# Token mixing, causal attention and top-6 of 64 experts layer

A Trainium2 kernel in raw Bass, and a series of changes to it. Each change is traced through the code, then its result is given.

The kernel mixes four token groups per image, then for 16 images of 128 tokens runs a norm, causal attention, a second norm, a shared expert and routing. `image_loop` pipelines these images on all engines: the vector engine does the norms and routing, the tensor engine the matmuls, and Pool masks keys and scatters each token's `row` six times into `slots_dram`. Tables made from the expert counts then drive `tile_loop` over NT = 160 tiles: SP loads expert weights into `wring` and rows into `xring`, and Pool adds each result into one of four `acc_dram` buffers. Parity buffers and rings are reused, and counting semaphores such as `scattered`, `xn_transposed`, `xt_in` and `added` order their reuse.

## The inputs

The reference program's inputs, by name, type and shape:

~~~text
x: float32 [16, 4, 128, 256]
L0_tok_w1: float32 [32, 128]
L0_tok_b1: float32 [32]
L0_tok_w2: float32 [512, 32]
L0_tok_b2: float32 [512]
L0_attn_W_qkv: float32 [768, 256]
L0_attn_b_qkv: float32 [768]
L0_attn_W_o: float32 [256, 256]
L0_attn_b_o: float32 [256]
L0_ffn_gate_w: float32 [64, 256]
L0_ffn_gate_bias: float32 [64]
L0_ffn_eg_w: float32 [64, 128, 256]
L0_ffn_eu_w: float32 [64, 128, 256]
L0_ffn_ed_w: float32 [64, 256, 128]
L0_ffn_sg_w: float32 [256, 256]
L0_ffn_su_w: float32 [256, 256]
L0_ffn_sd_w: float32 [256, 256]
~~~

## The kernel

This version passes the check below. Parts that the changes do not touch are left out, as marked.

~~~python
import concourse.bass as bass
from concourse import mybir
from contextlib import ExitStack
F32 = mybir.dt.float32
BF16 = mybir.dt.bfloat16
I32 = mybir.dt.int32
ALU = mybir.AluOpType
ACT = mybir.ActivationFunctionType
AX = mybir.AxisListType.X
P = 128
NB = 16
NG = 4
D = 256
KT = D // P
TOKENS = NB * P
HID = 32
HEADS, HD = 16, 16
GH = 4
NGRP = HEADS // GH
E, INTER, TOPK = 64, 128, 6
EG, TOPG = 8, 4
EPS = 1e-5
BIG = 3.0e38
NEG = -1.0e30
REGION = TOKENS + P
SLOTS = E * REGION
ROW = D + 2 * TOPK + 1
W_AT, S_AT, ID_AT = D, D + TOPK, D + 2 * TOPK
NTILES = (TOKENS * TOPK - E) // P + E
U = 8
NT = -(-NTILES // U) * U
RING = 8
NACC = 4
WCOLS = KT * 2 * INTER + D
_at = 0
C_AT = {}
# ... lines 37 to 40 left out
C_COLS = _at
def wait(eng, sem, n):
    if not isinstance(n, int) or n > 0:
        eng.wait_ge(sem, n)
def build(nc, x, w1t, b1, w2t, b2, wqkv, bqk, bv, wo, bo, gate, gbias, sgu, sd, wexp, const, out):
    ds = bass.ds
    slots_dram = nc.dram_tensor("slot_rows", (SLOTS + P, ROW), F32, kind="Internal").ap()
    acc_dram = [nc.dram_tensor(f"acc{a}", (TOKENS + P, D), F32, kind="Internal").ap() for a in range(NACC)]
    with ExitStack() as ctx:
        def sb(name, shape, dt=F32):
            return ctx.enter_context(nc.sbuf_tensor(name, shape, dt))
        def psum(name):
            return ctx.enter_context(nc.psum_tensor(name, [P, 512], F32))
        def sem(name):
            return ctx.enter_context(nc.semaphore(name))
        const_sb = sb("const_sb", [P, C_COLS])
        def c(name, rows=P):
            at, n = C_AT[name]
            return const_sb[0:rows, at:at + n]
# ... lines 60 to 128 left out
        key8 = sb("key8", [P, 8])
        wraw = sb("wraw", [P, TOPK])
        wjunk = sb("wjunk", [P, TOPK, E])
        slot_ix = sb("slot_ix", [P, 2, TOPK], I32)
        sth = sb("sth", [P, D])
        sga = sb("sga", [P, D])
        sh = sb("sh", [P, D])
        sht = sb("sht", [P, KT, P])
        acc_sb = sb("acc_sb", [P, 2, D])
        cnt_i = sb("cnt_i", [E, 2], I32)
        nt_f = sb("nt_f", [E, 3])
        nt_b = sb("nt_b", [E, 1], BF16)
        cum = sb("cum", [E, 1])
        past = sb("past", [E, NT])
        pad_ix = sb("pad_ix", [1, E], I32)
        tab = sb("tab", [1, 4, NT])
        tabf = sb("tabf", [1, 4, NT + 1])
        tab_i = sb("tab_i", [1, 4, NT], I32)
        rank_i = sb("rank_i", [1, NT], I32)
        myslot = sb("myslot", [P, NT])
        flat = x_sb[:].rearrange("p b g d -> p (b g d)")
        wring = flat[:, 0:RING * WCOLS].rearrange("p (r n) -> p r n", r=RING)
        xring = flat[:, RING * WCOLS:RING * WCOLS + U * ROW].rearrange("p (r n) -> p r n", r=U)
        xt = sb("xt", [P, 2, KT, P])
        silu = sb("silu", [P, 2, INTER])
        hm = sb("hm", [P, 2, INTER])
        ht = sb("ht", [P, 2, P])
        wtile = sb("wtile", [P, NACC, 1])
        wtj = sb("wtj", [P, NACC, TOPK])
        y = sb("y", [P, NACC, D])
        ps = [psum(f"ps{i}") for i in range(8)]
        psS, psT, psO, psA, psX, psC = ps[0:2], ps[2:4], ps[4], ps[5], ps[6], ps[7]
        s = {}
        def S(name):
            if name not in s:
                s[name] = sem(name)
            return s[name]
        weights_in = [S(f"weights_in{i}") for i in range(15)]
        const_in = S("const_in")
        x_in = [S(f"x_in{i}") for i in range(4)]
        for name in ("consts_ready", "zeros_ready", "sum_act", "sum_dve", "tok_chain", "tok_hid", "tok_tanh", "tok_h",
# ... lines 170 to 173 left out
                     "pv_done", "ot_ready", "ot_turned", "c2_chain", "o_ready", "o_transposed", "ont_ready",
                     "proj_done", "c5_chain", "x2_ready", "x2_transposed", "x2t_ready", "gate_done", "gu_done",
                     "gate_tanh", "gu_tanh", "sh_chain", "sh_ready", "sh_transposed", "sht_ready", "shared_done",
                     "acc0_ready", "g_chain", "sel_ready", "pos_done", "key_read", "d_chain", "row_ready",
                     "t_chain", "t_count", "t_cum", "t_past", "t_rows", "t_rowf", "t_bcast", "tab_ready",
                     "pad_ready", "myslot_ready",
                     "xt_done", "xt_ready", "up_done", "silu_done", "h_ready", "h_turned", "ht_ready",
                     "down_done", "wt_done", "y_ready", "fin_ready"):
            S(name)
        scattered = [S(f"scattered{i}") for i in range(2)]
        acc0_in = [S(f"acc0_in{i}") for i in range(2)]
        acc_zero = S("acc_zero")
        padded = S("padded")
        w_in = [S(f"w_in{q}") for q in range(U)]
        xt_in = [S(f"xt_in{q}") for q in range(U)]
        added = [S(f"added{a}") for a in range(NACC)]
        fin_in = [S(f"fin_in{i}") for i in range(2)]
        fin_out = [S(f"fin_out{i}") for i in range(2)]
        CH = 4 * D
        NCH = TOKENS * D // P // CH
        fin_sb = flat.rearrange("p (i a n) -> p i a n", a=NACC, n=CH)
        block = ctx.enter_context(nc.Block())
        def image_loop(eng, step, first, last):
            for b in range(first, 2):
                step(b, b % 2)
            with eng.Fori(1, 7) as i:
                for par in range(2):
                    step(2 * i + par, par)
            for b in range(14, last + 1):
                step(b, b % 2)
        def has(b, lo=0, hi=NB - 1):
            return not isinstance(b, int) or lo <= b <= hi
        def tile_loop(eng, step, first, last):
            for t in range(first, U):
                step(0, t, t)
            with eng.Fori(1, NT // U - 1) as i:
                for q in range(U):
                    step(i, q, U * i + q)
            for t in range(NT - U, last + 1):
                step(NT // U - 1, t - (NT - U), t)
        @block.sync
        def _(sp):
            sp.dma_start(const_sb[:], const).then_inc(const_in, 16)
            sp.dma_start(w1_sb[:], w1t).then_inc(weights_in[0], 16)
            sp.dma_start(b1_sb[:], b1).then_inc(weights_in[1], 16)
            for j in range(4):
                sp.dma_start(x_sb[:, 4 * j:4 * j + 4, :, :].rearrange("p b g d -> p (b g) d"),
                             x[4 * j:4 * j + 4].rearrange("b g c d -> c (b g) d")).then_inc(x_in[j], 16)
            sp.dma_start(w2_sb[:], w2t).then_inc(weights_in[2], 16)
            sp.dma_start(b2_sb[:], b2).then_inc(weights_in[3], 16)
# ... lines 224 to 231 left out
            sp.dma_start(sd_sb[:], sd).then_inc(weights_in[12], 16)
            sp.wait_ge(const_in, 16)
            sp.wait_ge(S("zeros_ready"), 1)
            for a in range(NACC):
# ... lines 236 to 239 left out
                sp.dma_start(acc_dram[a][TOKENS:TOKENS + P, :], zeros[:, 0:D]).then_inc(acc_zero, 16)
            sp.dma_start(slots_dram[SLOTS:SLOTS + P, :], c("pad")).then_inc(acc_zero, 16)
            def store_acc0(b, par):
                d = b - 2
                if has(d):
                    sp.wait_ge(S("acc0_ready"), d + 1)
                    sp.dma_start(acc_dram[0][ds(d * P, P), :], acc_sb[:, par, :]).then_inc(acc0_in[par], 16)
            image_loop(sp, store_acc0, 0, NB + 1)
            sp.wait_ge(S("pad_ready"), 1)
            with sp.Fori(0, E) as e:
                at = sp.value_load(pad_ix[0:1, ds(e, 1)], min_val=0, max_val=SLOTS - P)
                sp.dma_start(slots_dram[ds(at, P), :], c("pad")).then_inc(padded, 16)
            sp.wait_ge(padded, 16 * E)
            sp.wait_ge(acc_zero, 16 * (NACC * 5 - 4 + 1))
            for par in range(2):
                sp.wait_ge(scattered[par], 16 * TOPK * NB // 2)
                sp.wait_ge(acc0_in[par], 16 * NB // 2)
            sp.wait_ge(S("tab_ready"), 4)
            def load_tile(i, q, t):
                wait(sp, S("down_done"), t - RING + 1)
                ex = sp.value_load(tab_i[0:1, 1, ds(t, 1)], min_val=0, max_val=E - 1)
                slot = sp.value_load(tab_i[0:1, 2, ds(t, 1)], min_val=0, max_val=RING - 1)
                fresh = sp.value_load(tab_i[0:1, 3, ds(t, 1)], min_val=0, max_val=1)
                sp.dma_start(wring[:, ds(slot, 1), :], wexp[ds(ex, 1)].rearrange("a p d -> p a d"),
                             cond=fresh).then_inc(w_in[q], 16)
                wait(sp, added[q % NACC], 16 * ((U * i + q - q % NACC) // NACC - 1) if isinstance(i, int)
                     else 16 * (2 * i + q // NACC - 1))
                at = sp.value_load(tab_i[0:1, 0, ds(t, 1)], min_val=0, max_val=SLOTS)
                sp.dma_start(xring[:, q, :], slots_dram[ds(at, P), :]).then_inc(xt_in[q], 16)
            tile_loop(sp, load_tile, 0, NT - 1)
            for a in range(NACC):
                sp.wait_ge(added[a], 16 * (NT // NACC))
            for j in range(NCH):
                for a in range(NACC):
                    sp.dma_start(fin_sb[:, j, a, :], acc_dram[a][j * 4 * P:(j + 1) * 4 * P, :].rearrange(
                        "(p n) d -> p (n d)", p=P)).then_inc(fin_in[j % 2], 16)
                if j:
# ... lines 277 to 283 left out
                sp.wait_ge(fin_out[k], 16 * NCH // 2)
        @block.gpsimd
        def _(pool):
            nc.gpsimd.memset(zeros[:], 0.0).then_inc(S("zeros_ready"), 1)
            pool.wait_ge(const_in, 16)
            def step(b, par):
                d, a = b - 2, b + 1
                if has(d):
                    pool.wait_ge(S("row_ready"), d + 1)
                    pool.sem_inc(S("pool_step"), 1)
                    for k in range(TOPK):
                        nc.gpsimd.indirect_dma_start(
                            out=slots_dram, out_offset=bass.IndirectOffsetOnAxis(ap=slot_ix[:, par, k:k + 1], axis=0),
                            in_=row[:, par, :], in_offset=None).then_inc(scattered[par], 16)
                if has(a):
                    q = 1 - par
                    pool.wait_ge(S("qk_ready"), 4 * a + 4)
                    wait(pool, S("scores_done"), NGRP * (a - 1))
                    for m in range(2):
                        nc.gpsimd.tensor_tensor(
                            kmask[:, q, 8 * m:8 * m + 8, :],
                            kt[:, q, m, :].unsqueeze(1).to_broadcast([P, 8, P]),
                            c("head").unsqueeze(2).to_broadcast([P, 8, P]), ALU.mult).then_inc(S("kmask_ready"), 1)
            image_loop(pool, step, -1, NB + 1)
            def add_tile(i, q, t):
                a = q % NACC
                turn = 2 * i + q // NACC
                pool.wait_ge(S("y_ready"), t + 1)
                wait(pool, added[a], 16 * turn)
                pool.sem_inc(S("pool_step"), 1)
                nc.gpsimd.indirect_dma_start(
                    out=acc_dram[a],
                    out_offset=bass.IndirectOffsetOnAxis(ap=xring[:, q, ID_AT:ID_AT + 1].bitcast(I32), axis=0),
                    in_=y[:, a, :], in_offset=None, compute_op=ALU.add).then_inc(added[a], 16)
            tile_loop(pool, add_tile, 0, NT - 1)
        @block.scalar
        def _(act):
            for j in range(4):
                act.wait_ge(x_in[j], 16)
# ... lines 323 to 333 left out
            def step(b, par):
                a, cc, d = b + 1, b - 1, b - 2
                q = 1 - par
                def exp(g):
                    n, sp = NGRP * b + g, g % 2
                    act.wait_ge(S("shift_done"), n + 1)
                    wait(act, S("prob_transposed"), n - 1)
                    nc.scalar.activation(prob[:, sp], sdif[:, sp], ACT.Exp, scale=HD ** -0.5).then_inc(
                        S("exp_done"), 1)
                def turn(g):
                    n, sp = NGRP * b + g, g % 2
                    act.wait_ge(S("prob_transposed"), n + 1)
                    wait(act, S("pv_done"), n - 1)
                    nc.scalar.copy(probt[:, sp].rearrange("p a k -> p (a k)"), psT[sp][:]).then_inc(
                        S("probt_ready"), 1)
# ... lines 349 to 358 left out
                if has(a):
                    act.wait_ge(S("xn_transposed"), a + 1)
                    wait(act, S("v_done"), a - 1)
                    nc.scalar.copy(xnt[:, q].rearrange("p a k -> p (a k)"), psA[:, 0:D]).then_inc(S("xnt_ready"), 1)
# ... lines 363 to 415 left out
        def _(dve):
            tok = [0]
            def link(ins, chain, base, count):
                count[0] += 1
                ins.then_inc(S(chain), 1)
                dve.wait_ge(S(chain), base + count[0])
            def start(chain):
                dve.sem_clear(S(chain))
                return [0]
            dve.wait_ge(const_in, 16)
            nc.vector.tensor_copy(ident_b[:], ident)
            for g in range(GH):
# ... lines 428 to 459 left out
            link(nc.vector.scalar_tensor_tensor(
                out=wtok[:], in0=psA[:, 0:NG * NB].rearrange("p (g b) -> p b g", g=NG), scalar=0.5,
                in1=b2_sb[:].unsqueeze(1).to_broadcast([P, NB, NG]), op0=ALU.mult, op1=ALU.add),
                "tok_chain", 0, tok)
            link(nc.vector.tensor_reduce(wsm[:, 0, :], wtok[:], axis=AX, op=ALU.max), "tok_chain", 0, tok)
            nc.vector.tensor_tensor(wshift[:], wtok[:], wsm[:, 0, :].unsqueeze(2).to_broadcast([P, NB, NG]),
                                    ALU.subtract).then_inc(S("tok_shift"), 1)
            dve.wait_ge(S("tok_exp"), 1)
            link(nc.vector.tensor_reduce(wsm[:, 1, :], wexpd[:], axis=AX, op=ALU.add), "tok_chain", 0, tok)
            link(nc.vector.reciprocal(wsm[:, 2, :], wsm[:, 1, :]), "tok_chain", 0, tok)
            link(nc.vector.tensor_tensor(wtok[:], wexpd[:], wsm[:, 2, :].unsqueeze(2).to_broadcast([P, NB, NG]),
                                         ALU.mult), "tok_chain", 0, tok)
            def norm(free, src, dst, st, mv, rs, chain, base, n, done):
                link(nc.vector.bn_stats(st[:], src), chain, base, n)
                link(nc.vector.bn_aggr(mv[:], st[:]), chain, base, n)
                v, y, r, z = rs[:, 0:1], rs[:, 1:2], rs[:, 2:3], rs[:, 3:4]
                link(nc.vector.tensor_scalar(v, mv[:, 1:2], EPS, None, ALU.add), chain, base, n)
                link(nc.vector.tensor_single_scalar(z.bitcast(I32), v.bitcast(I32), 1, ALU.arith_shift_right),
                     chain, base, n)
                link(nc.vector.tensor_scalar(y.bitcast(I32), z.bitcast(I32), -1.0, float(0x5F3759DF), ALU.mult,
                                             ALU.add), chain, base, n)
                link(nc.vector.scalar_tensor_tensor(out=r, in0=y, scalar=v, in1=y, op0=ALU.mult, op1=ALU.mult),
                     chain, base, n)
                link(nc.vector.tensor_scalar(z, r, 0.375, -1.25, ALU.mult, ALU.add), chain, base, n)
                link(nc.vector.tensor_tensor(z, z, r, ALU.mult), chain, base, n)
                link(nc.vector.scalar_tensor_tensor(out=y, in0=z, scalar=1.875, in1=y, op0=ALU.add, op1=ALU.mult),
                     chain, base, n)
                link(nc.vector.scalar_tensor_tensor(out=r, in0=y, scalar=v, in1=y, op0=ALU.mult, op1=ALU.mult),
                     chain, base, n)
                link(nc.vector.tensor_scalar(z, r, -0.5, 1.5, ALU.mult, ALU.add), chain, base, n)
                link(nc.vector.tensor_tensor(y, y, z, ALU.mult), chain, base, n)
                free()
                nc.vector.tensor_scalar(dst, src, mv[:, 0:1], y, ALU.subtract, ALU.mult).then_inc(
                    S(done), 1)
            def mix_norm(a, q):
                n, base = start("a_chain"), 0
                hb = h_all[:, ds(a, 1), :].rearrange("p a d -> p (a d)")
                def xg(g):
                    return x_sb[:, ds(a, 1), g, :].rearrange("p a d -> p (a d)")
                def wg(g):
                    return wtok[:, ds(a, 1), g:g + 1].rearrange("p a d -> p (a d)")
                link(nc.vector.tensor_scalar(hb, xg(0), wg(0), None, ALU.mult), "a_chain", base, n)
                for g in range(1, NG):
                    link(nc.vector.scalar_tensor_tensor(out=hb, in0=xg(g), scalar=wg(g), in1=hb, op0=ALU.mult,
                                                        op1=ALU.add), "a_chain", base, n)
                norm(lambda: wait(dve, S("xn_transposed"), a - 1), hb, xn[:, q, :], st1, mv1, rs1, "a_chain", base, n, "ln1_done")
            def softmax_shift(b, g):
                n, sp = NGRP * b + g, g % 2
                s3 = psS[sp][:].rearrange("p (a k) -> p a k", a=GH)
                dve.wait_ge(S("scores_done"), n + 1)
                nc.vector.tensor_reduce(smax[:, sp, :], s3, axis=AX, op=ALU.max).then_inc(S("max_done"), 1)
                dve.wait_ge(S("max_done"), n + 1)
                wait(dve, S("exp_done"), n - 1)
                nc.vector.tensor_tensor(sdif[:, sp], s3, smax[:, sp, :].unsqueeze(2).to_broadcast([P, GH, P]),
                                        ALU.subtract).then_inc(S("shift_done"), 1)
            def v_evac(a, q):
                dve.wait_ge(S("v_done"), a + 1)
                wait(dve, S("pv_done"), NGRP * (a - 1))
                nc.vector.tensor_tensor(vaug[:, q, :, 0:HD], psA[:, 0:D].rearrange("p (h d) -> p h d", d=HD),
                                        bv_sb[:].rearrange("p (h d) -> p h d", d=HD), ALU.add).then_inc(
                    S("v_ready"), 1)
            def normalise(cc):
                o3 = psX[:].rearrange("p (h d) -> p h d", d=2 * HD)
                dve.wait_ge(S("ot_turned"), cc + 1)
                nc.vector.reciprocal(rden[:], o3[:, :, HD:HD + 1].rearrange("p h o -> p (h o)")).then_inc(
                    S("c2_chain"), 1)
                dve.wait_ge(S("c2_chain"), cc + 1)
                wait(dve, S("o_transposed"), cc)
                nc.vector.tensor_tensor(o_sb[:].rearrange("p (h d) -> p h d", d=HD), o3[:, :, 0:HD],
                                        rden[:].unsqueeze(2).to_broadcast([P, HEADS, HD]), ALU.mult).then_inc(
                    S("o_ready"), 1)
            def residual_norm(cc, q):
                n, base = start("c5_chain"), 0
                hb = h_all[:, ds(cc, 1), :].rearrange("p a d -> p (a d)")
                dve.wait_ge(S("proj_done"), cc + 1)
                link(nc.vector.tensor_tensor(proj[:], psC[:, D:2 * D], bo_sb[:], ALU.add), "c5_chain", base, n)
                link(nc.vector.tensor_tensor(hb, hb, proj[:], ALU.add), "c5_chain", base, n)
                norm(lambda: wait(dve, scattered[q], 8 * TOPK * (cc - q)), hb, row[:, q, 0:D], st2, mv2, rs2, "c5_chain", base, n, "x2_ready")
            def shared_act(cc):
                dve.wait_ge(S("gu_tanh"), cc + 1)
                nc.vector.scalar_tensor_tensor(out=sga[:], in0=sth[:], scalar=1.0, in1=psC[:, 0:D], op0=ALU.add,
                                               op1=ALU.mult).then_inc(S("sh_chain"), 1)
                dve.wait_ge(S("sh_chain"), cc + 1)
                wait(dve, S("sh_transposed"), cc)
                nc.vector.scalar_tensor_tensor(out=sh[:], in0=sga[:], scalar=0.5, in1=psC[:, D:2 * D],
                                               op0=ALU.mult, op1=ALU.mult).then_inc(S("sh_ready"), 1)
            def route(cc, q):
                n, base = start("g_chain"), 0
                def lk(ins):
                    link(ins, "g_chain", base, n)
                dve.wait_ge(S("gate_tanh"), cc + 1)
                lk(nc.vector.scalar_tensor_tensor(out=score[:], in0=gth[:], scalar=0.5, in1=gbias_half[:],
                                                  op0=ALU.mult, op1=ALU.add))
                lk(nc.vector.tensor_reduce(gmx[:, 0:EG], score[:].rearrange("p (g e) -> p g e", g=EG), axis=AX,
                                           op=ALU.max))
                lk(nc.vector.max(gmx8[:], gmx[:]))
                lk(nc.vector.match_replace(gmr[:], gmx8[:], gmx[:], -BIG))
                lk(nc.vector.tensor_scalar(gsel[:], gmr[:, 0:EG], -BIG, None, ALU.is_equal))
                mk = masked[:, q, :]
                lk(nc.vector.tensor_tensor(mk[:, 0:E].rearrange("p (g e) -> p g e", g=EG),
# ... lines 560 to 567 left out
                nc.vector.tensor_copy(row[:, q, ID_AT:ID_AT + 1].bitcast(I32),
                                      c("ids")[:, ds(cc, 1)].bitcast(I32)).then_inc(S("sel_ready"), 1)
            def place(d, q):
                n, base = start("d_chain"), 0
                def lk(ins):
                    link(ins, "d_chain", base, n)
# ... lines 574 to 587 left out
            def acc0(d, q):
                dve.wait_ge(S("shared_done"), d + 1)
                wait(dve, acc0_in[q], 8 * (d - q))
                nc.vector.tensor_tensor(acc_sb[:, q, :], psC[:, D:2 * D],
                                        h_all[:, ds(d, 1), :].rearrange("p a d -> p (a d)"), ALU.add).then_inc(
                    S("acc0_ready"), 1)
            dve.wait_ge(weights_in[6], 16)
            dve.wait_ge(weights_in[8], 16)
            mix_norm(0, 0)
            def step(b, par):
                q = 1 - par
                if has(b):
                    softmax_shift(b, 0)
                if has(b - 2):
                    place(b - 2, par)
                if has(b):
                    softmax_shift(b, 1)
                if has(b - 2):
                    acc0(b - 2, par)
                if has(b - 1):
                    normalise(b - 1)
                if has(b):
                    softmax_shift(b, 2)
                if has(b + 1):
                    v_evac(b + 1, q)
                if has(b - 1):
                    residual_norm(b - 1, q)
                if has(b):
                    softmax_shift(b, 3)
                if has(b + 2):
                    mix_norm(b + 2, par)
                if has(b - 1):
                    shared_act(b - 1)
                    route(b - 1, q)
            image_loop(dve, step, -1, NB + 1)
            tn = [0]
            def lt(ins):
                link(ins, "t_chain", 0, tn)
            dve.wait_ge(S("t_count"), 1)
            lt(nc.vector.tensor_scalar(cnt_i[:, 0:1], psX[0:E, 0:1], float(P - 1), None, ALU.add))
            lt(nc.vector.tensor_single_scalar(cnt_i[:, 1:2], cnt_i[:, 0:1], 7, ALU.arith_shift_right))
            lt(nc.vector.tensor_copy(nt_f[:, 1:2], cnt_i[:, 1:2]))
            nc.vector.tensor_scalar(nt_f[:, 2:3], nt_f[:, 1:2], 0.0, None, ALU.is_gt)
            lt(nc.vector.scalar_tensor_tensor(out=tab[:, 0, 0:E], in0=psX[0:1, E:2 * E], scalar=-1.0,
                                              in1=c("ebase", 1), op0=ALU.add, op1=ALU.add))
            nc.vector.tensor_copy(pad_ix[:], tab[:, 0, 0:E]).then_inc(S("pad_ready"), 1)
            nc.vector.tensor_copy(nt_b[:], nt_f[:, 1:2]).then_inc(S("t_rows"), 1)
            dve.wait_ge(S("t_cum"), 1)
            lt(nc.vector.tensor_copy(cum[:], psX[0:E, 0:1]))
            nc.vector.tensor_scalar(past[:], c("tile", E), cum[:, 0:1], None, ALU.is_ge).then_inc(S("t_rows"), 1)
            dve.wait_ge(S("t_past"), 1)
            ex, before, rank = (psX[0:1, k * NT:(k + 1) * NT] for k in range(3))
            lt(nc.vector.tensor_tensor(tab[:, 1, :], c("tile", 1), before, ALU.subtract))
            lt(nc.vector.tensor_scalar(tab[:, 1, :], tab[:, 1, :], float(P), None, ALU.mult))
            lt(nc.vector.scalar_tensor_tensor(out=tab[:, 2, :], in0=ex, scalar=float(REGION), in1=tab[:, 1, :],
                                              op0=ALU.mult, op1=ALU.add))
            nc.vector.tensor_scalar(tab[:, 3, :], tab[:, 2, :], float(SLOTS), None, ALU.min).then_inc(
                S("t_rowf"), 1)
            dve.wait_ge(S("t_rowf"), 1)
            nc.vector.tensor_copy(tab_i[:, 0, :], tab[:, 3, :]).then_inc(S("tab_ready"), 1)
            nc.vector.tensor_scalar(tab_i[:, 1, :], ex, float(E - 1), None, ALU.min).then_inc(S("tab_ready"), 1)
            lt(nc.vector.tensor_copy(rank_i[:], rank))
            lt(nc.vector.tensor_copy(tabf[:, 2, 1:NT + 1], rank))
            nc.vector.tensor_single_scalar(tab_i[:, 2, :], rank_i[:], RING - 1, ALU.bitwise_and).then_inc(
                S("tab_ready"), 1)
            nc.vector.tensor_tensor(tab_i[:, 3, :], tabf[:, 2, 1:NT + 1], tabf[:, 2, 0:NT],
                                    ALU.not_equal).then_inc(S("tab_ready"), 1)
            dve.wait_ge(S("t_bcast"), 1)
            nc.vector.tensor_scalar(myslot[:], psC[:, 0:NT], c("part"), None, ALU.add).then_inc(
                S("myslot_ready"), 1)
            dve.wait_ge(S("myslot_ready"), 1)
            def tile_step(i, q, t):
                if has(t, 0, NT - 1):
                    dve.wait_ge(xt_in[q], 16 * i + 16)
                    wait(dve, S("y_ready"), t - NACC + 1)
                    nc.vector.scalar_tensor_tensor(
                        out=wtj[:, q % NACC, :], in0=xring[:, q, S_AT:S_AT + TOPK], scalar=myslot[:, ds(t, 1)],
                        in1=xring[:, q, W_AT:W_AT + TOPK], op0=ALU.is_equal, op1=ALU.mult,
                        accum_out=wtile[:, q % NACC, :]).then_inc(S("wt_done"), 1)
                    dve.wait_ge(S("silu_done"), t + 1)
# ... lines 668 to 671 left out
                if has(v, 0, NT - 1):
# ... lines 673 to 675 left out
                    wait(dve, added[a], 16 * turn)
                    nc.vector.tensor_scalar(y[:, a, :], ps[6 + q % 2][:, 0:D], wtile[:, a, :], None,
                                            ALU.mult).then_inc(S("y_ready"), 1)
            tile_loop(dve, tile_step, 0, NT + 1)
# ... lines 680 to 688 left out
        def _(pe):
            def mm(*a, **k):
                return nc.tensor.matmul(*a, **k)
            def both(dst, lhs, rhs):
                for k in range(KT):
                    last = mm(dst, lhs(k), rhs(k), start=k == 0, stop=k == KT - 1)
                return last
# ... lines 696 to 707 left out
            def step(b, par):
                a, cc, d, q = b + 1, b - 1, b - 2, 1 - par
                def scores(g):
                    n, sp = NGRP * b + g, g % 2
                    pe.wait_ge(S("kmask_ready"), 2 * b + 2)
                    wait(pe, S("shift_done"), n - 1)
                    mm(psS[sp][:], ident_b[:], causal_b[:].rearrange("p a k -> p (a k)"), start=True, stop=False)
                    mm(psS[sp][:], qt[:, par, g // 2, :],
                       kmask[:, par, GH * g:GH * g + GH, :].rearrange("p a k -> p (a k)"),
                       start=False, stop=True).then_inc(S("scores_done"), 1)
                def turn(g):
                    n, sp = NGRP * b + g, g % 2
                    pe.wait_ge(S("exp_done"), n + 1)
                    wait(pe, S("probt_ready"), n - 1)
                    for j in range(GH):
                        last = nc.tensor.transpose(psT[sp][:, j * P:(j + 1) * P], prob[:, sp, j, :], ident)
                    last.then_inc(S("prob_transposed"), 1)
                def pv(g):
                    n, sp = NGRP * b + g, g % 2
                    pe.wait_ge(S("probt_ready"), n + 1)
                    pe.wait_ge(S("v_ready"), b + 1)
                    wait(pe, S("ot_ready"), b)
                    for j in range(GH):
                        last = mm(psO[32 * j:32 * j + 32, g * P:(g + 1) * P], vaug[:, par, GH * g + j, :],
                                  probt[:, sp, j, :], start=True, stop=True)
                    last.then_inc(S("pv_done"), 1)
                def two(dst, src, done):
                    for k in range(KT):
                        last = nc.tensor.transpose(dst[:, k * P:(k + 1) * P], src[:, k * P:(k + 1) * P], ident)
                    last.then_inc(S(done), 1)
                if has(b):
                    scores(0)
# ... lines 740 to 745 left out
                if has(a):
                    pe.wait_ge(S("ln1_done"), a + 1)
                    wait(pe, S("v_ready"), a)
                    two(psA, xn[:, q, :], "xn_transposed")
# ... lines 750 to 752 left out
                if has(d):
                    pe.wait_ge(S("sht_ready"), d + 1)
                    both(psC[:, D:2 * D], lambda k: sht[:, k, :], lambda k: sd_sb[:, k, :]).then_inc(
                        S("shared_done"), 1)
                if has(cc):
# ... lines 758 to 779 left out
                if has(a):
                    pe.wait_ge(S("qk_ready"), 4 * a + 4)
                    both(psA[:, 0:D], lambda k: xnt[:, q, k, :], lambda k: wqkv_sb[:, k, 2 * D:3 * D]).then_inc(
                        S("v_done"), 1)
                if has(b):
                    scores(3)
                    turn(2)
                if has(cc):
                    pe.wait_ge(S("ont_ready"), cc + 1)
                    both(psC[:, D:2 * D], lambda k: ont[:, k, :], lambda k: wo_sb[:, k, :]).then_inc(
                        S("proj_done"), 1)
                if has(b):
                    pv(2)
                if has(cc):
                    pe.wait_ge(S("x2_ready"), cc + 1)
                    two(psX, row[:, q, :], "x2_transposed")
                if has(b):
                    turn(3)
                if has(cc):
                    pe.wait_ge(S("x2t_ready"), cc + 1)
                    both(psX[:, 0:E], lambda k: x2t[:, k, :], lambda k: gate_sb[:, k, :]).then_inc(
                        S("gate_done"), 1)
                    both(psC[:], lambda k: x2t[:, k, :], lambda k: sgu_sb[:, k, :]).then_inc(S("gu_done"), 1)
                if has(b):
                    pv(3)
# ... lines 805 to 814 left out
            pe.wait_ge(S("t_rowf"), 1)
            mm(psC[:, 0:NT], ones_f[0:1, :], tab[:, 3, :], start=True, stop=True).then_inc(S("t_bcast"), 1)
            pe.wait_ge(S("tab_ready"), 4)
            pe.wait_ge(S("myslot_ready"), 1)
            def tile_step(i, q, t):
                u = t + 1
                if has(u, 0, NT - 1):
                    uq = (q + 1) % U
                    turn = i if q < U - 1 else i + 1
                    if isinstance(i, int) and t == -1:
                        turn = 0
                    pe.wait_ge(xt_in[uq], 16 * turn + 16)
                    wait(pe, S("xt_ready"), u - 1)
                    for k in range(KT):
                        last = nc.tensor.transpose(psT[uq % 2][:, k * P:(k + 1) * P],
                                                   xring[:, uq, k * P:(k + 1) * P], ident)
                    last.then_inc(S("xt_done"), 1)
                if has(t, 0, NT - 1):
                    slot = pe.value_load(tab_i[0:1, 2, ds(t, 1)], min_val=0, max_val=RING - 1)
                    pe.wait_ge(S("xt_ready"), t + 1)
                    pe.wait_ge(w_in[q], 16 * i + 16)
                    wait(pe, S("h_ready"), t - 1)
                    both(psS[q % 2][:, 0:2 * INTER], lambda k: xt[:, q % 2, k, :],
                         lambda k: wring[:, ds(slot, 1), k * 2 * INTER:(k + 1) * 2 * INTER]).then_inc(
                        S("up_done"), 1)
                v = t - 1
                if has(v, 0, NT - 1):
                    vq = (q - 1) % 2
                    pe.wait_ge(S("h_ready"), v + 1)
                    wait(pe, S("ht_ready"), v - 1)
                    nc.tensor.transpose(ps[4 + vq][:, 0:P], hm[:, vq, :], ident).then_inc(S("h_turned"), 1)
                v = t - 2
                if has(v, 0, NT - 1):
                    vq = q % 2
                    slot = pe.value_load(tab_i[0:1, 2, ds(v, 1)], min_val=0, max_val=RING - 1)
                    pe.wait_ge(S("ht_ready"), v + 1)
                    wait(pe, S("y_ready"), v - 1)
                    mm(ps[6 + vq][:, 0:D], ht[:, vq, :], wring[:, ds(slot, 1), KT * 2 * INTER:WCOLS],
                       start=True, stop=True).then_inc(S("down_done"), 1)
            tile_loop(pe, tile_step, -1, NT + 1)
_ARGS = ("x", "w1t", "b1", "w2t", "b2", "wqkv", "bqk", "bv", "wo", "bo", "gate", "gbias", "sgu", "sd", "wexp",
         "const")
def kernel(x, L0_tok_w1, L0_tok_b1, L0_tok_w2, L0_tok_b2, L0_attn_W_qkv, L0_attn_b_qkv, L0_attn_W_o, L0_attn_b_o,
           L0_ffn_gate_w, L0_ffn_gate_bias, L0_ffn_eg_w, L0_ffn_eu_w, L0_ffn_ed_w, L0_ffn_sg_w, L0_ffn_su_w,
           L0_ffn_sd_w):
    import numpy as np
    import concourse.bacc as bacc
    from concourse.bass_utils import run_bass_kernel_spmd
    def rows(w):
        w = np.asarray(w)
        return np.ascontiguousarray(w.T.reshape(KT, P, w.shape[0]).transpose(1, 0, 2))
    const = np.zeros((P, C_COLS), np.float32)
    def put(name, v):
        at, n = C_AT[name]
        const[:, at:at + n] = v
    p = np.arange(P)
    put("ident", np.eye(P))
    put("causal", np.where(p[None, :] > p[:, None], NEG, 0.0))
    put("before", p[:, None] < p[None, :])
    put("head", p[:, None] // HD == np.arange(8)[None, :])
    put("ebase", np.arange(E)[None, :] * REGION + 1)
# ... lines 876 to 897 left out
    aps = [nc.dram_tensor(n, arrays[n].shape, mybir.dt.from_np(arrays[n].dtype), kind="ExternalInput").ap()
           for n in _ARGS]
    out = nc.dram_tensor("out", (TOKENS, D), F32, kind="ExternalOutput").ap()
# ... lines 901 to 904 left out
~~~

## The check

Each version is built for the chip and then run in the instruction-level simulator with its race detector on. The run must end, and the outputs must be finite and agree with the reference within bounds. A version can fail by a data race (a PSUM bank conflict among them), a semaphore race, a deadlock, NaN or inf, wrong values, a read of memory that it has not written, or a refusal by the build. The simulator fills memory that was never written with NaN and refuses most reads of bytes that still belong to an earlier tile.

## Change 1, to the kernel above

~~~diff
--- before.py
+++ after.py
@@ -290,7 +290,7 @@
                 d, a = b - 2, b + 1
                 if has(d):
                     pool.wait_ge(S("row_ready"), d + 1)
-                    pool.sem_inc(S("pool_step"), 1)
+                    pool.wait_ge(const_in, 16)
                     for k in range(TOPK):
                         nc.gpsimd.indirect_dma_start(
                             out=slots_dram, out_offset=bass.IndirectOffsetOnAxis(ap=slot_ix[:, par, k:k + 1], axis=0),
@@ -469,7 +469,7 @@
             link(nc.vector.reciprocal(wsm[:, 2, :], wsm[:, 1, :]), "tok_chain", 0, tok)
             link(nc.vector.tensor_tensor(wtok[:], wexpd[:], wsm[:, 2, :].unsqueeze(2).to_broadcast([P, NB, NG]),
                                          ALU.mult), "tok_chain", 0, tok)
-            def norm(free, src, dst, st, mv, rs, chain, base, n, done):
+            def norm(src, dst, st, mv, rs, chain, base, n, done):
                 link(nc.vector.bn_stats(st[:], src), chain, base, n)
                 link(nc.vector.bn_aggr(mv[:], st[:]), chain, base, n)
                 v, y, r, z = rs[:, 0:1], rs[:, 1:2], rs[:, 2:3], rs[:, 3:4]
@@ -488,7 +488,6 @@
                      chain, base, n)
                 link(nc.vector.tensor_scalar(z, r, -0.5, 1.5, ALU.mult, ALU.add), chain, base, n)
                 link(nc.vector.tensor_tensor(y, y, z, ALU.mult), chain, base, n)
-                free()
                 nc.vector.tensor_scalar(dst, src, mv[:, 0:1], y, ALU.subtract, ALU.mult).then_inc(
                     S(done), 1)
             def mix_norm(a, q):
@@ -502,7 +501,8 @@
                 for g in range(1, NG):
                     link(nc.vector.scalar_tensor_tensor(out=hb, in0=xg(g), scalar=wg(g), in1=hb, op0=ALU.mult,
                                                         op1=ALU.add), "a_chain", base, n)
-                norm(lambda: wait(dve, S("xn_transposed"), a - 1), hb, xn[:, q, :], st1, mv1, rs1, "a_chain", base, n, "ln1_done")
+                wait(dve, S("xn_transposed"), a - 1)
+                norm(hb, xn[:, q, :], st1, mv1, rs1, "a_chain", base, n, "ln1_done")
             def softmax_shift(b, g):
                 n, sp = NGRP * b + g, g % 2
                 s3 = psS[sp][:].rearrange("p (a k) -> p a k", a=GH)
@@ -534,7 +534,9 @@
                 dve.wait_ge(S("proj_done"), cc + 1)
                 link(nc.vector.tensor_tensor(proj[:], psC[:, D:2 * D], bo_sb[:], ALU.add), "c5_chain", base, n)
                 link(nc.vector.tensor_tensor(hb, hb, proj[:], ALU.add), "c5_chain", base, n)
-                norm(lambda: wait(dve, scattered[q], 8 * TOPK * (cc - q)), hb, row[:, q, 0:D], st2, mv2, rs2, "c5_chain", base, n, "x2_ready")
+                wait(dve, scattered[q], 16 * TOPK * (cc - q) // 2 if isinstance(cc, int)
+                     else 8 * TOPK * (cc - q))
+                norm(hb, row[:, q, 0:D], st2, mv2, rs2, "c5_chain", base, n, "x2_ready")
             def shared_act(cc):
                 dve.wait_ge(S("gu_tanh"), cc + 1)
                 nc.vector.scalar_tensor_tensor(out=sga[:], in0=sth[:], scalar=1.0, in1=psC[:, 0:D], op0=ALU.add,
~~~

The change replaces `pool.sem_inc(S("pool_step"), 1)` before the `slots_dram` scatters with `pool.wait_ge(const_in, 16)`, and moves the `xn_transposed` and `scattered[q]` waits from inside `norm` to just before its calls. Two things are to be checked: whether each scatter reads `slot_ix` and `row` only after `row_ready` reaches `d + 1`, and whether the earlier waits can always be met and still protect `xn` and `row`.

Pool's `step` waits with `pool.wait_ge(S("row_ready"), d + 1)`, then with `pool.wait_ge(const_in, 16)`, and then issues six `indirect_dma_start` calls. The load of `const_sb` raises `const_in` by 16, and Pool met that threshold before `image_loop`, so the new wait never blocks, and no printed line waits on `pool_step`. The Trainium skill, "DMA: Bandwidth & Descriptors", says that a DMA's waits happen on the issuing sequencer before dispatch. The reads of `slot_ix` and `row` therefore follow `row_ready`.

`xn[:, q, :]` last held image a - 2, whose transposes bring `xn_transposed` to a - 1, the awaited value. For `row[:, q, 0:D]`, (cc - q)/2 earlier images each give 6 × 16 = 96, which is 48 × (cc - q) in both spellings. Each wait still stands before the final `tensor_scalar` that writes `dst`.

The waits move ahead of twelve `link` instructions. These raise only `a_chain` or `c5_chain`, which the vector engine awaits itself. The awaited transposes and scatters belong to images two earlier and need none of the twelve, so the waits can be met.

Verdict: it passes the check.

Result: the version passed the check.

## Change 2, to the kernel above

~~~diff
--- before.py
+++ after.py
@@ -194,9 +194,9 @@
         fin_sb = flat.rearrange("p (i a n) -> p i a n", a=NACC, n=CH)
         block = ctx.enter_context(nc.Block())
         def image_loop(eng, step, first, last):
-            for b in range(first, 2):
+            for b in range(first, 4):
                 step(b, b % 2)
-            with eng.Fori(1, 7) as i:
+            with eng.Fori(2, 7) as i:
                 for par in range(2):
                     step(2 * i + par, par)
             for b in range(14, last + 1):
~~~

The change makes `image_loop` emit steps 2 and 3 as unrolled Python steps and starts its `Fori` at 2 instead of 1. Two things are to be checked: whether every engine still runs each step once, in order and with the same parity, and whether the `has` guards and `wait` thresholds give steps 2 and 3 the same work and counts with integer `b` as with a loop register.

`range(first, 4)` now ends with steps 2 and 3, called as `step(b, b % 2)` with parities 0 and 1. `Fori(2, 7)` runs i = 2 to 6 and calls `step(2 * i + par, par)`, which gives steps 4 to 13. The tail still starts at 14. Every step occurs once, in rising order and with par = b % 2. Since the sequence lies in `image_loop` itself, each engine that calls it gets the same one.

`has` returns true for any register. For b = 2 and 3 the integer arguments run from b - 2 = 0 to b + 2 = 5, all inside 0 to 15, so the same branches are emitted. Thresholds use the same formulas: Pool awaits `scores_done` 8 and 12, `v_evac` awaits `pv_done` 8 and 12, and `mix_norm` awaits `xn_transposed` 3 and 4.

`wait` drops only integer thresholds of zero or less. In the printed lines these are `scattered[1]` for cc = 1 and `acc0_in` for d = 0 and 1, each the first use of its slot. With a register they would be waits for at least 0, which hold at once.

Verdict: it passes the check.

Result: the version passed the check.

## Change 3, to the kernel above

~~~diff
--- before.py
+++ after.py
@@ -7,6 +7,7 @@
 ALU = mybir.AluOpType
 ACT = mybir.ActivationFunctionType
 AX = mybir.AxisListType.X
+SP, PE = mybir.EngineType.SP, mybir.EngineType.PE
 P = 128
 NB = 16
 NG = 4
@@ -143,7 +144,7 @@
         pad_ix = sb("pad_ix", [1, E], I32)
         tab = sb("tab", [1, 4, NT])
         tabf = sb("tabf", [1, 4, NT + 1])
-        tab_i = sb("tab_i", [1, 4, NT], I32)
+        tab_i = sb("tab_i", [1, NT, 4], I32)
         rank_i = sb("rank_i", [1, NT], I32)
         myslot = sb("myslot", [P, NT])
         flat = x_sb[:].rearrange("p b g d -> p (b g d)")
@@ -211,6 +212,12 @@
                     step(i, q, U * i + q)
             for t in range(NT - U, last + 1):
                 step(NT // U - 1, t - (NT - U), t)
+        def loaded(src, engine, most):
+            why = "the table's making bounds it for any counts"
+            _, vals = nc.values_load_multi_w_load_instructions(src, engines=[engine], min_val=0, max_val=max(most),
+                                                               skip_runtime_bounds_check_because=why)
+            return [nc.s_assert_within(v, 0, m, skip_runtime_bounds_check_because=why)
+                    for v, m in zip(vals, most)]
         @block.sync
         def _(sp):
             sp.dma_start(const_sb[:], const).then_inc(const_in, 16)
@@ -247,7 +254,7 @@
             image_loop(sp, store_acc0, 0, NB + 1)
             sp.wait_ge(S("pad_ready"), 1)
             with sp.Fori(0, E) as e:
-                at = sp.value_load(pad_ix[0:1, ds(e, 1)], min_val=0, max_val=SLOTS - P)
+                at, = loaded(pad_ix[0:1, ds(e, 1)], SP, (SLOTS - P,))
                 sp.dma_start(slots_dram[ds(at, P), :], c("pad")).then_inc(padded, 16)
             sp.wait_ge(padded, 16 * E)
             sp.wait_ge(acc_zero, 16 * (NACC * 5 - 4 + 1))
@@ -257,14 +264,12 @@
             sp.wait_ge(S("tab_ready"), 4)
             def load_tile(i, q, t):
                 wait(sp, S("down_done"), t - RING + 1)
-                ex = sp.value_load(tab_i[0:1, 1, ds(t, 1)], min_val=0, max_val=E - 1)
-                slot = sp.value_load(tab_i[0:1, 2, ds(t, 1)], min_val=0, max_val=RING - 1)
-                fresh = sp.value_load(tab_i[0:1, 3, ds(t, 1)], min_val=0, max_val=1)
+                at, slot, ex, fresh = loaded(tab_i[0:1, ds(t, 1), :].rearrange("p a b -> p (a b)"), SP,
+                                             (SLOTS, RING - 1, E - 1, 1))
                 sp.dma_start(wring[:, ds(slot, 1), :], wexp[ds(ex, 1)].rearrange("a p d -> p a d"),
                              cond=fresh).then_inc(w_in[q], 16)
                 wait(sp, added[q % NACC], 16 * ((U * i + q - q % NACC) // NACC - 1) if isinstance(i, int)
                      else 16 * (2 * i + q // NACC - 1))
-                at = sp.value_load(tab_i[0:1, 0, ds(t, 1)], min_val=0, max_val=SLOTS)
                 sp.dma_start(xring[:, q, :], slots_dram[ds(at, P), :]).then_inc(xt_in[q], 16)
             tile_loop(sp, load_tile, 0, NT - 1)
             for a in range(NACC):
@@ -644,13 +649,13 @@
             nc.vector.tensor_scalar(tab[:, 3, :], tab[:, 2, :], float(SLOTS), None, ALU.min).then_inc(
                 S("t_rowf"), 1)
             dve.wait_ge(S("t_rowf"), 1)
-            nc.vector.tensor_copy(tab_i[:, 0, :], tab[:, 3, :]).then_inc(S("tab_ready"), 1)
-            nc.vector.tensor_scalar(tab_i[:, 1, :], ex, float(E - 1), None, ALU.min).then_inc(S("tab_ready"), 1)
+            nc.vector.tensor_copy(tab_i[:, :, 0], tab[:, 3, :]).then_inc(S("tab_ready"), 1)
+            nc.vector.tensor_scalar(tab_i[:, :, 2], ex, float(E - 1), None, ALU.min).then_inc(S("tab_ready"), 1)
             lt(nc.vector.tensor_copy(rank_i[:], rank))
             lt(nc.vector.tensor_copy(tabf[:, 2, 1:NT + 1], rank))
-            nc.vector.tensor_single_scalar(tab_i[:, 2, :], rank_i[:], RING - 1, ALU.bitwise_and).then_inc(
+            nc.vector.tensor_single_scalar(tab_i[:, :, 1], rank_i[:], RING - 1, ALU.bitwise_and).then_inc(
                 S("tab_ready"), 1)
-            nc.vector.tensor_tensor(tab_i[:, 3, :], tabf[:, 2, 1:NT + 1], tabf[:, 2, 0:NT],
+            nc.vector.tensor_tensor(tab_i[:, :, 3], tabf[:, 2, 1:NT + 1], tabf[:, 2, 0:NT],
                                     ALU.not_equal).then_inc(S("tab_ready"), 1)
             dve.wait_ge(S("t_bcast"), 1)
             nc.vector.tensor_scalar(myslot[:], psC[:, 0:NT], c("part"), None, ALU.add).then_inc(
@@ -830,7 +835,7 @@
                                                    xring[:, uq, k * P:(k + 1) * P], ident)
                     last.then_inc(S("xt_done"), 1)
                 if has(t, 0, NT - 1):
-                    slot = pe.value_load(tab_i[0:1, 2, ds(t, 1)], min_val=0, max_val=RING - 1)
+                    slot, = loaded(tab_i[0:1, ds(t, 1), 1:2].rearrange("p a b -> p (a b)"), PE, (RING - 1,))
                     pe.wait_ge(S("xt_ready"), t + 1)
                     pe.wait_ge(w_in[q], 16 * i + 16)
                     wait(pe, S("h_ready"), t - 1)
@@ -846,7 +851,7 @@
                 v = t - 2
                 if has(v, 0, NT - 1):
                     vq = q % 2
-                    slot = pe.value_load(tab_i[0:1, 2, ds(v, 1)], min_val=0, max_val=RING - 1)
+                    slot, = loaded(tab_i[0:1, ds(v, 1), 1:2].rearrange("p a b -> p (a b)"), PE, (RING - 1,))
                     pe.wait_ge(S("ht_ready"), v + 1)
                     wait(pe, S("y_ready"), v - 1)
                     mm(ps[6 + vq][:, 0:D], ht[:, vq, :], wring[:, ds(slot, 1), KT * 2 * INTER:WCOLS],
~~~

The change lays `tab_i` out as `[1, NT, 4]` with reordered columns, and replaces the `value_load` calls with a `loaded` helper that fetches several values together and skips runtime bounds checks. Two things are to be checked: whether each column the vector engine writes matches the value unpacked as `at`, `slot`, `ex` or `fresh`, and whether every loaded value stays within its declared bound and is ready when read.

The vector engine writes `tab_i[:, :, 0]` from `tab[:, 3, :]`, the row start. It writes column 1 from `rank_i` masked with RING - 1, column 2 from `ex` and column 3 from the `not_equal` of neighbouring ranks. `load_tile` reads the four values of tile t and unpacks `at, slot, ex, fresh`, which is that order. Both tensor-engine loads take `1:2`, the slot. The table keeps 4 × 160 integers, and each value comes from the same expression as before.

The bounds `(SLOTS, RING - 1, E - 1, 1)` follow the same order. Column 0 passed `ALU.min` with SLOTS, column 1 is a three-bit mask, column 2 passed `min` with E - 1, and a comparison gives 0 or 1. `pad_ix` keeps its bound SLOTS - P.

Four instructions each raise `tab_ready` by 1, and both SP and the tensor engine wait for 4 before their tile loops, so all columns are written. `pad_ready` precedes the `pad_ix` loads. `at` is now loaded before the wait on `added`, but the table is already complete, and the `xring` DMA still stands behind that wait.

Verdict: it passes the check.

Result: the version passed the check.

## Change 4, to the kernel above

~~~diff
--- before.py
+++ after.py
@@ -264,7 +264,6 @@
                              cond=fresh).then_inc(w_in[q], 16)
                 wait(sp, added[q % NACC], 16 * ((U * i + q - q % NACC) // NACC - 1) if isinstance(i, int)
                      else 16 * (2 * i + q // NACC - 1))
-                at = sp.value_load(tab_i[0:1, 0, ds(t, 1)], min_val=0, max_val=SLOTS)
                 sp.dma_start(xring[:, q, :], slots_dram[ds(at, P), :]).then_inc(xt_in[q], 16)
             tile_loop(sp, load_tile, 0, NT - 1)
             for a in range(NACC):
~~~

The change deletes the `value_load` from `tab_i` that sets `at` in `load_tile`, leaving the following DMA from `slots_dram[ds(at, P), :]` as it was. Two things are to be checked: whether the `at` that `load_tile` resolves holds the row start of tile `t`, and whether the DMA into `xring[:, q, :]` still starts only after the earlier readers of that slot are done.

Inside `load_tile` the deleted line was the only assignment to `at`, so Python now takes the name from the enclosing SP function. There `at` is set in `with sp.Fori(0, E) as e:` by `sp.value_load(pad_ix[0:1, ds(e, 1)], ...)`. After the loop it holds the value of e = 63, `pad_ix` element 63. The row start of tile t, `tab_i[0:1, 0, ds(t, 1)]`, is no longer read by SP.

The DMA into `xring[:, q, :]` remains behind `wait(sp, added[q % NACC], ...)`. Its threshold 16 × (2i + q//4 - 1) includes the add of tile t - 8, the previous user of slot q, so the slot's reuse is still ordered.

The source rows decide. All 160 tiles load the same 128 rows starting at `pad_ix[63]`, which the last trip of the pad loop filled with `c("pad")` and SP awaited through `padded`. The address is in range, so nothing is refused. The `row` contents scattered at the tiles' own starts never reach `xring`, the tile matmuls multiply padding, and the routed experts' contributions are missing from the output.

Verdict: it gives wrong values.

Result: the version gave wrong values.

~~~text
output 0 (16, 128, 256): relative error 5.341e-01 (under 2e-2 is asked for); farthest at (13, 121, 48): 1.3188931941986084 for -5.303465366363525
~~~
